# A change to a kernel

A Trainium2 kernel in raw Bass. Each change is traced through the code before it is run; then its result is given, and at the end why.

## The inputs

The reference program's inputs, by name, type and shape:

~~~text
L0_attn_a_u: float32 [2, 512, 256]
L0_attn_a_W_in: float32 [1288, 256]
L0_attn_a_conv_w: float32 [768, 1, 4]
L0_attn_a_conv_b: float32 [768]
L0_attn_a_dt_bias: float32 [8]
L0_attn_a_A_log: float32 [8]
L0_attn_a_D: float32 [8]
L0_attn_a_norm_w: float32 [512]
L0_attn_a_W_out: float32 [256, 512]
L0_attn_b_Wq: float32 [256, 256]
L0_attn_b_bq: float32 [256]
L0_attn_b_Wk: float32 [256, 256]
L0_attn_b_bk: float32 [256]
L0_attn_b_Wv: float32 [256, 256]
L0_attn_b_bv: float32 [256]
L0_attn_b_Wo: float32 [256, 256]
L0_attn_b_bo: float32 [256]
L0_attn_b_pk: float32 [1, 4, 256]
L0_attn_b_pv: float32 [1, 4, 256]
L0_ffn_Wr: float32 [256, 8]
L0_ffn_br: float32 [8]
L0_ffn_W1: float32 [256, 1024]
L0_ffn_b1: float32 [1024]
L0_ffn_W2: float32 [1024, 256]
L0_ffn_b2: float32 [256]
L0_ffn_A1: float32 [8, 16, 256]
L0_ffn_B1: float32 [8, 1024, 16]
L0_ffn_A2: float32 [8, 16, 1024]
L0_ffn_B2: float32 [8, 256, 16]
~~~

## The kernel

This version passes the check below. Parts that the changes do not touch are left out, as marked.

~~~python
import math
from contextlib import ExitStack
import concourse.bass as bass
from concourse import mybir
P = 128
BATCH, SEQ, DM = 2, 512, 256
TPB = SEQ // P
NT = BATCH * TPB
KD = DM // P
EPS = 1e-5
DI, DS, NH, HD, DCONV = 512, 128, 8, 64, 4
CD = DI + 2 * DS
CT = CD // P
IN_PROJ = DI + CD + NH
ET = DI // P
AH, AD, PRE, TOPK = 16, 16, 4, 64
SLOT = 32
QT = AH * SLOT // P
HPT = P // SLOT
SENT = -3.0e38
NEG = -1.0e30
GH = 4
YR, ER, NR = 4, 3, 4
DEPTH = 16
AIM = TOPK - DEPTH // 2
FAR = (DEPTH - 1.5) ** 2
SHIFT = 2.0
DIAG = P + PRE
NE, RK, FF = 8, 16, 1024
FT = FF // P
LORA = 2.0
F32 = mybir.dt.float32
BF16 = mybir.dt.bfloat16
I32 = mybir.dt.int32
U32 = mybir.dt.uint32
ALU = mybir.AluOpType
ACT = mybir.ActivationFunctionType
AX_X = mybir.AxisListType.X
RADD = bass.bass_isa.ReduceOp.add
C_CW, C_CB, C_NW, C_B1, C_BQ, C_BK = 0, 24, 30, 34, 42, 46
NCOL = 50
R_DTB, R_AL, R_D, R_BR, R_B2, R_BV, R_BO = 0, 8, 16, 24, 32, 288, 544
NROW = 800
class Tiles:
    pass
def place(nc, ctx):
    def sb(name, shape, dt=F32):
        return ctx.enter_context(nc.sbuf_tensor(name, shape, dt))
    T = Tiles()
    T.x = sb("x", [P, NT, DM])
    T.xn = sb("xn", [P, NT, DM])
    T.xnT = sb("xnT", [P, BATCH, KD, SEQ])
    T.ln_st = sb("ln_st", [P, NT, 6])
    T.ln_mv = sb("ln_mv", [P, NT, 2])
# ... lines 55 to 71 left out
    T.after = sb("after", [P, P])
# ... lines 73 to 80 left out
    T.ps = ctx.enter_context(nc.psum_tensor("ps", [P, 8, 512], F32))
    return T
def start_up(nc, T, d):
    with ExitStack() as ctx:
        s_load = ctx.enter_context(nc.semaphore("s_load"))
        s_zero = ctx.enter_context(nc.semaphore("s_zero"))
        s_const = ctx.enter_context(nc.semaphore("s_const"))
        s_nw = ctx.enter_context(nc.semaphore("s_nw"))
# ... lines 89 to 108 left out
            def _(sp):
                for dst, src in loads:
                    sp.dma_start(dst, src).then_inc(s_load, 16)
                sp.wait_ge(s_load, 16 * len(loads))
# ... lines 113 to 142 left out
            def _(dve):
                dve.wait_ge(s_load, 16 * len(loads))
                for e in range(ET):
                    dve.tensor_scalar(T.w_out[:, e, :], T.w_out[:, e, :], T.cols[:, C_NW + e:C_NW + e + 1], None,
                                      ALU.mult).then_inc(s_nw, 1)
                dve.wait_ge(s_nw, ET)
        with nc.Block() as block:
            @block.gpsimd
            def _(pool):
                for sem in (s_load, s_zero, s_const, s_nw):
                    pool.sem_clear(sem)
class Norm:
    def __init__(self, nc, ctx, T, tag):
        def sem(name):
            return ctx.enter_context(nc.semaphore(f"{tag}_{name}"))
        self.T = T
        self.stat = sem("stat")
        self.mean = sem("mean")
        self.var_eps = sem("var_eps")
        self.rstd = sem("rstd")
        self.normed = sem("normed")
        self.turned = sem("turned")
        self.ready = sem("ready")
# ... lines 166 to 178 left out
    def gpsimd(self, pool, b):
        T, lo, hi = self.T, b * TPB, (b + 1) * TPB
        pool.wait_ge(self.var_eps, b + 1)
        pool.tensor_tensor(T.ln_r[:, lo:hi], T.ln_ve[:, lo:hi], T.half[:, lo:hi], ALU.pow).then_inc(self.rstd, 1)
    def tensor(self, pe, b):
        T = self.T
        for t in range(TPB):
            pe.wait_ge(self.normed, b * TPB + t + 1)
            for k in range(KD):
                last = pe.transpose(T.ps[:, k, t * P:(t + 1) * P], T.xn[:, b * TPB + t, k * P:(k + 1) * P],
                                    T.ident[:, :])
        last.then_inc(self.turned, 1)
    def scalar(self, act, b):
        T = self.T
        act.wait_ge(self.turned, b + 1)
        act.activation(T.xnT[:, b, :, :], T.ps[:, 0:KD, :], ACT.Copy).then_inc(self.ready, 1)
def mamba(nc, T):
    with ExitStack() as ctx:
        def sb(name, shape, dt=F32):
            return ctx.enter_context(nc.sbuf_tensor("m_" + name, shape, dt))
        def sem(name):
            return ctx.enter_context(nc.semaphore("m_" + name))
        ps = T.ps
        acc = sb("acc", [P, 2, SEQ])
        xcT = sb("xcT", [P, CT, SEQ])
        zs = sb("zs", [P, TPB, DI])
        NS = TPB * NH
# ... lines 206 to 251 left out
        s_xd = sem("xd")
        s_y = sem("y")
        s_stp = sem("stp")
        s_state = sem("state")
# ... lines 256 to 266 left out
        def heads(ap):
            return ap.rearrange("p (h q) -> p h q", h=NH)
        def per_head(ap, n=HD):
            return ap.unsqueeze(2).to_broadcast([P, NH, n])
        @block.tensor
        def _(pe):
            for b in range(BATCH):
# ... lines 274 to 304 left out
                for c in range(TPB):
# ... lines 306 to 330 left out
                    for h in range(NH):
                        last = pe.matmul(ps[:, Y1, h * HD:(h + 1) * HD], mix[:, q, h, :],
                                         xh[:, q, h * HD:(h + 1) * HD], start=True, stop=True)
                    last.then_inc(s_y, 1)
                    if c < TPB - 1:
                        pe.wait_ge(s_xw, n + 1)
# ... lines 337 to 350 left out
                def silu(i):
                    act.wait_ge(s_conv, i + 1)
                    act.activation(xcT[:, i % CT, :], acc[:, i % 2, :], ACT.Silu).then_inc(s_silu, 1)
# ... lines 354 to 389 left out
        def _(pool):
            for b in range(BATCH):
# ... lines 392 to 395 left out
                for c in range(TPB):
# ... lines 397 to 407 left out
                    if c >= 2:
                        pool.wait_ge(s_stp, b * (TPB - 1) + c - 1)
                    elif b:
                        pool.wait_ge(s_stp, b * (TPB - 1))
                    pool.tensor_tensor(heads(xw[:, q, :]), heads(xh[:, q, :]), per_head(dw[:, c * NH:(c + 1) * NH]),
# ... lines 413 to 416 left out
        def _(dve):
            done = [0]
            def link(ins):
                done[0] += 1
                ins.then_inc(s_dve, 1)
                dve.wait_ge(s_dve, done[0])
            for b in range(BATCH):
                norm.vector(dve, b)
                for ct in range(CT):
                    i = b * CT + ct
                    dve.wait_ge(s_pre, i + 1)
                    for lag in range(1, DCONV):
                        w = T.cols[:, C_CW + 4 * ct + 3 - lag:C_CW + 4 * ct + 4 - lag]
                        ins = dve.scalar_tensor_tensor(acc[:, i % 2, lag:SEQ], ps[:, XB[i % 2], 0:SEQ - lag], w,
                                                       acc[:, i % 2, lag:SEQ], ALU.mult, ALU.add)
                        if lag < DCONV - 1:
                            link(ins)
                        else:
                            ins.then_inc(s_conv, 1)
                dve.wait_ge(s_dt, b + 1)
# ... lines 437 to 464 left out
                for c in range(TPB):
# ... lines 466 to 471 left out
                    if n >= 2:
                        dve.wait_ge(s_y, n - 1)
                    for h in range(NH):
                        ins = dve.scalar_tensor_tensor(mix[:, q, h, :], decay[:, q, h, :],
                                                       dts[:, c * NH + h:c * NH + h + 1], gm[:, q, :], ALU.mult,
                                                       ALU.mult)
                    ins.then_inc(s_mix, 1)
                    dve.wait_ge(s_y, n + 1)
                    dve.wait_ge(s_ex, b + 1)
                    dve.wait_ge(s_xd, n + 1)
# ... lines 482 to 487 left out
                    if n >= 2:
                        dve.wait_ge(s_ygTp, n - 1)
                    dve.tensor_tensor(yg[:, q, :], y[:, 2 if c else 0, :], zs[:, c, :], ALU.mult).then_inc(s_yg, 1)
                    if c < TPB - 1:
                        if c:
# ... lines 493 to 495 left out
                        if c:
                            dve.tensor_tensor(state[:, c % 2, :], st_dec[:, :], ps[:, STP, :],
                                              ALU.add).then_inc(s_state, 1)
                        else:
                            dve.tensor_copy(state[:, c % 2, :], ps[:, STP, :]).then_inc(s_state, 1)
                    dve.wait_ge(s_ssq, n + 1)
# ... lines 502 to 508 left out
def ffn(nc, T, tag, out=None):
    with ExitStack() as ctx:
        def sb(name, shape, dt=F32):
            return ctx.enter_context(nc.sbuf_tensor(f"{tag}_{name}", shape, dt))
        def sem(name):
            return ctx.enter_context(nc.semaphore(f"{tag}_{name}"))
        ps = T.ps
# ... lines 516 to 529 left out
        tm = sb("tm", [P, 2, 2, P])
        tmT = sb("tmT", [P, 2, SEQ])
        aT = sb("aT", [P, 2, FT, SEQ])
        t2 = sb("t2", [P, 2, 3, P])
        t2T = sb("t2T", [P, 2, P])
# ... lines 535 to 542 left out
        s_tmT = sem("tmT")
        s_h0 = sem("h0")
        s_g0 = sem("g0")
        s_h1 = sem("h1")
# ... lines 547 to 558 left out
        def by_rank(ap):
            return ap.rearrange("p (e r) -> p e r", e=NE)
        def per_rank(ap):
            return ap.unsqueeze(2).to_broadcast([P, NE, RK])
        @block.tensor
        def _(pe):
# ... lines 565 to 585 left out
                def second(f):
                    i = b * FT + f
                    pe.wait_ge(s_g0, i + 1)
                    pe.matmul(ps[:, HB[f % 4], :], T.b1l[:, f * P:(f + 1) * P], tmT[:, 1, :], start=False, stop=True,
                              skip_group_check=True).then_inc(s_h1, 1)
# ... lines 591 to 632 left out
                def gelu(f, s, ready, done):
                    i = b * FT + f
                    act.wait_ge(ready, i + 1)
                    act.activation(aT[:, s, f, :], ps[:, HB[f % 4], :], ACT.Gelu_apprx_tanh,
                                   bias=T.cols[:, C_B1 + f:C_B1 + f + 1]).then_inc(done, 1)
# ... lines 638 to 647 left out
        def _(pool):
            for b in range(BATCH):
                norm.gpsimd(pool, b)
# ... lines 651 to 653 left out
            def link(ins):
                done[0] += 1
                ins.then_inc(s_dve, 1)
                dve.wait_ge(s_dve, done[0])
# ... lines 658 to 708 left out
        def _(sp):
            if out is not None:
                for g in range(NT):
                    b, t = divmod(g, TPB)
                    sp.wait_ge(s_x, g + 1)
                    sp.dma_start(out[b, t * P:(t + 1) * P, :], T.x[:, g, :]).then_inc(s_out, 16)
                sp.wait_ge(s_out, 16 * NT)
def attention(nc, T):
    with ExitStack() as ctx:
        def sb(name, shape, dt=F32):
            return ctx.enter_context(nc.sbuf_tensor("a_" + name, shape, dt))
        def sem(name):
            return ctx.enter_context(nc.semaphore("a_" + name))
        ps = T.ps
        WMAX = SEQ + PRE
        ROUNDS = TOPK // 8
        VW = SLOT
        TAIL = GH * PRE
        qT = sb("qT", [P, QT, SEQ])
        kT = sb("kT", [P, QT, WMAX])
        v = sb("v", [P, TPB, AH, VW])
# ... lines 730 to 739 left out
        gain = sb("gain", [P, TPB, AH])
        y = sb("y", [P, YR, GH, WMAX])
        k_tok = y[:, 0, :, 0:SEQ]
        q_tok = y[:, 1, 0:2, 0:SEQ]
        prod = y[:, 1, 2, 0:SEQ]
        E = sb("E", [P, ER, GH, WMAX])
        ymax = sb("ymax", [P, YR, GH])
        nmax = sb("nmax", [P, NR, GH])
        junk = sb("junk", [P, 3, GH, WMAX], BF16)
        c0 = sb("c0", [P, 2, GH])
        c1 = sb("c1", [P, 2, GH])
        c2 = sb("c2", [P, 2, GH])
        w = sb("w", [P, 8, GH])
        off0 = sb("off0", [P, 2, GH])
        move = sb("move", [P, 2, GH])
        thr1 = sb("thr1", [P, 2, GH])
        thr2 = sb("thr2", [P, 2, GH])
        below = sb("below", [P, GH, WMAX])
        m16 = sb("m16", [P, 2, GH, DEPTH])
# ... lines 759 to 765 left out
        m8 = sb("m8", [P, ROUNDS, 8])
        prT = sb("prT", [P, 2, SEQ])
        tail = sb("tail", [P, 2, TAIL])
        tailT = sb("tailT", [TAIL, P])
# ... lines 770 to 792 left out
        s_sc = sem("sc")
        s_y = sem("y")
        s_nmax = sem("nmax")
        s_c0 = sem("c0")
        s_c1 = sem("c1")
        s_c2 = sem("c2")
        s_thr1 = sem("thr1")
        s_thr2 = sem("thr2")
        s_m16 = sem("m16")
        s_rank = sem("rank")
        s_flag = sem("flag")
        s_E = sem("E")
# ... lines 805 to 809 left out
        s_tailT = sem("tailT")
        s_ohT = sem("ohT")
        s_back = sem("back")
        s_vt = sem("vt")
        s_pv = sem("pv")
        s_on = sem("on")
        s_oTp = sem("oTp")
        s_oT = sem("oT")
        s_f = sem("f")
        s_x = sem("x")
        s_dve = sem("dve")
        s_pool = sem("pool")
        s_gen = sem("gen")
        s_ht = sem("ht")
        s_low = sem("low")
        block = ctx.enter_context(nc.Block())
        QB, VB = (2, 3, 4, 5), (6, 7)
        KTB, GB, QTB, QGB = (2, 3), (4, 5), (2, 3), (6, 7)
        SC, TB, HT, OB = (2, 4), (6, 7), 1, 0
        FB, FO = (2, 3), (4, 5)
        GPT = AH // GH
        GPB = TPB * GPT
        NG = BATCH * GPB
        LAG = 4
        def place_of(g):
            half, j = divmod(g % GPB, GPB // 2)
            return g // GPB, ((1, 2), (3, 0))[half][j % 2], j // 2 * GH
        def width(g):
            return (place_of(g)[1] + 1) * P + PRE
        def wide(i):
            return ps[:, SC[i % 2]:SC[i % 2] + 2, :].rearrange("p a c -> p (a c)")
        def steps(b):
            return range(b * GPB - 1, (b + 1) * GPB + LAG)
        def mine(b, g):
            return b * GPB <= g < (b + 1) * GPB
        @block.tensor
        def _(pe):
            def project(b):
                xT = T.xnT[:, b, :, :]
                norm.tensor(pe, b)
                pe.wait_ge(norm.ready, b + 1)
                for i in range(2 * QT):
                    wt, m = (T.wk, T.wq)[i // QT], i % QT
                    if i >= 4:
                        pe.wait_ge(s_qkT, b * 2 * QT + i - 3)
                    for k in range(KD):
                        last = pe.matmul(ps[:, QB[i % 4], :], wt[:, k, m * P:(m + 1) * P], xT[:, k, :], start=(k == 0),
                                         stop=(k == KD - 1))
                    last.then_inc(s_qk, 1)
                for t in range(TPB):
                    if t >= 2:
                        pe.wait_ge(s_vs, b * TPB + t - 1)
                    for k in range(KD):
                        last = pe.matmul(ps[:, VB[t % 2], 0:DM], xT[:, k, t * P:(t + 1) * P], T.wv[:, k, :],
                                         start=(k == 0), stop=(k == KD - 1))
                    last.then_inc(s_v, 1)
                pe.wait_ge(s_qkT, (b + 1) * 2 * QT)
            def moments(b):
                for j in range(TPB):
                    n = b * TPB + j
                    if j >= 2:
                        pe.wait_ge(s_ktok, n - 1)
                    for m in range(QT):
                        last = pe.transpose(ps[:, KTB[j % 2], m * P:(m + 1) * P], kT[:, m, j * P:(j + 1) * P],
                                            T.ident[:, :])
                    last.then_inc(s_kt, 1)
                pe.wait_ge(s_ktok, (b + 1) * TPB)
                for m in range(QT):
                    for j in range(TPB):
                        kt = k_tok[:, j, m * P:(m + 1) * P]
                        pe.matmul(ps[:, GB[0], m * P:(m + 1) * P], kt, kt, start=(j == 0), stop=(j == TPB - 1))
                    for j in range(TPB):
                        last = pe.matmul(ps[:, GB[1], m:m + 1], k_tok[:, j, m * P:(m + 1) * P], T.ones[:, 0:1],
                                         start=(j == 0), stop=(j == TPB - 1))
                last.then_inc(s_gram, 1)
                pe.wait_ge(s_vs, (b + 1) * TPB)
                for t in range(TPB):
                    n = b * TPB + t
                    if t >= 2:
                        pe.wait_ge(s_qtok, n - 1)
                    for m in range(QT):
                        last = pe.transpose(ps[:, QTB[t % 2], m * P:(m + 1) * P], qT[:, m, t * P:(t + 1) * P],
                                            T.ident[:, :])
                    last.then_inc(s_qt, 1)
                    pe.wait_ge(s_gm, b + 1)
                    if t:
                        pe.wait_ge(s_mom, n)
                    for m in range(QT):
                        q = qT[:, m, t * P:(t + 1) * P]
                        pe.matmul(ps[:, QGB[0], m * P:(m + 1) * P], q, gram[:, m, :], start=True, stop=True)
                        last = pe.matmul(ps[:, QGB[1], m * HPT:(m + 1) * HPT], q, k_sum[:, m, :], start=True, stop=True)
                    last.then_inc(s_qg, 1)
                pe.wait_ge(s_mom, (b + 1) * TPB)
                pe.wait_ge(s_one, 4)
                pe.wait_ge(s_vt, 16 * (b + 1) * (GH + 1))
            def scores(g, u):
                b, t, h0 = place_of(g)
                i, h = g * GH + u, h0 + u
                if i >= 2:
                    pe.wait_ge(s_y, i - 1)
                m, r = h // HPT, SLOT * (h % HPT)
                q = qT[r:r + AD, m, t * P:(t + 1) * P]
                out = wide(i)
                lo, top = t * P, min(width(g), SEQ)
                pe.matmul(out[:, 0:top], q, kT[r:r + AD, m, 0:top], start=True, stop=False, skip_group_check=True)
                last = pe.matmul(out[:, lo:top], T.ident_b[:, :], T.mask_b[:, 0:top - lo], start=False, stop=True,
                                 skip_group_check=True)
                if width(g) > SEQ:
                    pe.matmul(out[:, SEQ:WMAX], q, kT[r:r + AD, m, SEQ:WMAX], start=True, stop=False,
                              skip_group_check=True)
                    last = pe.matmul(out[:, SEQ:WMAX], T.ident_b[:, :], T.mask_b[:, P:DIAG], start=False, stop=True,
                                     skip_group_check=True)
                last.then_inc(s_sc, 1)
            def turn_tails(g):
                pe.wait_ge(s_tail, g + 1)
                if g:
                    pe.wait_ge(s_ohT, g)
                pe.transpose(ps[0:TAIL, HT, P:2 * P], tail[:, g % 2, :], T.ident[:, :]).then_inc(s_tt, 1)
            def turn(g, u):
                t, i = place_of(g)[1], g * GH + u
                if i >= 2:
                    pe.wait_ge(s_pT, i - 1)
                for j in range(t + 1):
                    last = pe.transpose(ps[:, TB[i % 2], j * P:(j + 1) * P], E[:, g % ER, u, j * P:(j + 1) * P],
                                        T.ident[:, :])
                last.then_inc(s_tp, 1)
            def values(g, u):
                b, t, h0 = place_of(g)
                i = g * GH + u
                pe.wait_ge(s_pT, i + 1)
                for j in range(t + 1):
                    last = pe.matmul(ps[u * SLOT:(u + 1) * SLOT, HT, 0:P], v[:, j, h0 + u, :],
                                     prT[:, i % 2, j * P:(j + 1) * P], start=(j == 0), stop=False,
                                     skip_group_check=True)
                last.then_inc(s_pv, 1)
                if u == GH - 1:
                    pe.matmul(ps[:, HT, 0:P], v_tail[:, t, h0:h0 + GH, :].rearrange("p h c -> p (h c)"), tailT[:, :],
                              start=False, stop=True, skip_group_check=True).then_inc(s_ht, 1)
            def turn_back(g):
                pe.wait_ge(s_ohT, g + 1)
                if g:
                    pe.wait_ge(s_on, g)
                pe.transpose(ps[:, OB, 0:P], ohT[:, :], T.ident[:, :]).then_inc(s_back, 1)
            def finish(n):
                pe.wait_ge(s_on, (n // TPB + 1) * GPB)
                if n % TPB >= 2:
                    pe.wait_ge(s_x, n - 1)
                for k in range(KD):
                    last = pe.transpose(ps[:, FB[n % 2], k * P:(k + 1) * P], o[:, n % TPB, k * P:(k + 1) * P],
                                        T.ident[:, :])
                last.then_inc(s_oTp, 1)
                pe.wait_ge(s_oT, n + 1)
                for k in range(KD):
                    last = pe.matmul(ps[:, FO[n % 2], 0:DM], oT[:, n % 2, k, :], T.wo[:, k, :], start=(k == 0),
                                     stop=(k == KD - 1))
                last.then_inc(s_f, 1)
            for b in range(BATCH):
                project(b)
                moments(b)
                for k in steps(b):
                    if mine(b, k + 1):
                        scores(k + 1, 0)
                        scores(k + 1, 1)
                    if mine(b, k - LAG):
                        g = k - LAG
                        turn_tails(g)
                        turn(g, 0)
                        for u in range(GH):
                            if u + 1 < GH:
                                turn(g, u + 1)
                            values(g, u)
                    if mine(b, k + 1):
                        for u in range(2, GH):
                            scores(k + 1, u)
                    if mine(b, k - LAG):
                        turn_back(k - LAG)
                for n in range(b * TPB, (b + 1) * TPB):
                    finish(n)
                pe.wait_ge(s_x, (b + 1) * TPB)
        @block.scalar
        def _(act):
            act.activation(bqs[:, :], T.cols[:, C_BQ:C_BQ + QT], ACT.Copy, scale=AD ** -0.5).then_inc(s_bqs, 1)
            act.wait_ge(s_bqs, 1)
            def project(b):
                norm.scalar(act, b)
                for i in range(2 * QT):
                    m = i % QT
                    act.wait_ge(s_qk, b * 2 * QT + i + 1)
                    if i >= QT:
                        ins = act.activation(qT[:, m, :], ps[:, QB[i % 4], :], ACT.Identity, bias=bqs[:, m:m + 1],
                                             scale=AD ** -0.5)
                    else:
                        ins = act.activation(kT[:, m, 0:SEQ], ps[:, QB[i % 4], :], ACT.Identity,
                                             bias=T.cols[:, C_BK + m:C_BK + m + 1])
                    ins.then_inc(s_qkT, 1)
            def moments(b):
                if b:
                    act.wait_ge(s_sel, b * GPB * GH)
                for j in range(TPB):
                    act.wait_ge(s_kt, b * TPB + j + 1)
                    act.activation(k_tok[:, j, :], ps[:, KTB[j % 2], :], ACT.Copy).then_inc(s_ktok, 1)
                for t in range(TPB):
                    act.wait_ge(s_qt, b * TPB + t + 1)
                    if t >= 2:
                        act.wait_ge(s_mom, b * TPB + t - 1)
                    act.activation(q_tok[:, t % 2, :], ps[:, QTB[t % 2], :], ACT.Copy).then_inc(s_qtok, 1)
                act.wait_ge(s_var, b + 1)
                act.activation(tmp[:, :, :], sd[:, :, :], ACT.Sqrt).then_inc(s_sd, 1)
            def count(g, n, bias, out, done, used):
                if g >= 2:
                    act.wait_ge(used, g - 1)
                if g:
                    act.wait_ge(done, g * GH)
                for u in range(GH):
                    if done is s_c0:
                        act.wait_ge(s_y, g * GH + u + 1)
                    act.activation(junk[:, n, u, 0:width(g)], y[:, g % YR, u, 0:width(g)], ACT.Sign, bias=bias[:, u:u + 1],
                                   scale=-1.0, accum_out=out[:, g % 2, u:u + 1]).then_inc(done, 1)
            def exponents(g):
                act.wait_ge(s_nmax, g + 1)
                if g >= ER:
                    act.wait_ge(s_tp, (g - ER + 1) * GH)
                for u in range(GH):
                    act.activation(E[:, g % ER, u, 0:width(g)], y[:, g % YR, u, 0:width(g)], ACT.Exp,
                                   bias=nmax[:, g % NR, u:u + 1]).then_inc(s_E, 1)
            def turn(g):
                t = place_of(g)[1]
                act.wait_ge(s_tt, g + 1)
                act.activation(tailT[:, :], ps[0:TAIL, HT, P:2 * P], ACT.Copy).then_inc(s_tailT, 1)
                for u in range(GH):
                    i = g * GH + u
                    act.wait_ge(s_tp, i + 1)
                    if i >= 2:
                        act.wait_ge(s_pv, i - 1)
                    act.activation(prT[:, i % 2, 0:(t + 1) * P], ps[:, TB[i % 2], 0:(t + 1) * P],
                                   ACT.Copy).then_inc(s_pT, 1)
            def take_heads(g):
                act.wait_ge(s_ht, g + 1)
                if g:
                    act.wait_ge(s_back, g)
                act.activation(ohT[:, :], ps[:, HT, 0:P], ACT.Copy).then_inc(s_ohT, 1)
            def turn_out(n):
                act.wait_ge(s_oTp, n + 1)
                act.activation(oT[:, n % 2, :, :], ps[:, FB[n % 2], 0:DM].rearrange("p (k t) -> p k t", k=KD),
                               ACT.Copy).then_inc(s_oT, 1)
            for b in range(BATCH):
                project(b)
                moments(b)
                act.wait_ge(s_thr0, b + 1)
                for k in steps(b):
                    if mine(b, k):
                        _, t, h0 = place_of(k)
                        count(k, 0, thr0[:, t, h0:h0 + GH], c0, s_c0, s_thr1)
                    if mine(b, k - 1):
                        act.wait_ge(s_thr1, k)
                        count(k - 1, 1, thr1[:, (k - 1) % 2, :], c1, s_c1, s_thr2)
                    if mine(b, k - 2):
                        exponents(k - 2)
                    if mine(b, k - LAG):
                        turn(k - LAG)
                    if mine(b, k - 2):
                        act.wait_ge(s_thr2, k - 1)
                        count(k - 2, 2, thr2[:, k % 2, :], c2, s_c2, s_rank)
                    if mine(b, k - LAG):
                        take_heads(k - LAG)
                for n in range(b * TPB, (b + 1) * TPB):
                    turn_out(n)
        @block.gpsimd
        def _(pool):
            done = [0]
            def link(ins):
                done[0] += 1
                ins.then_inc(s_pool, 1)
                pool.wait_ge(s_pool, done[0])
            pool.tensor_copy(kT[:, :, SEQ:WMAX], T.pre_k[:, :, :]).then_inc(s_one, 1)
            pool.memset(v[:, :, :, AD:AD + 1], 1.0).then_inc(s_one, 1)
            pool.memset(v[:, :, :, AD + 1:VW], 0.0).then_inc(s_one, 1)
            pool.memset(v_tail[:, :, :, :], 0.0).then_inc(s_one, 1)
            pool.wait_ge(s_one, 4)
            def first_thresholds(b):
                pool.wait_ge(s_mom, (b + 1) * TPB)
                if b:
                    pool.wait_ge(s_y, b * GPB * GH)
                    pool.wait_ge(s_c0, b * GPB * GH)
                link(pool.tensor_tensor(tmp[:, :, :], mom1[:, :, :], mom1[:, :, :], ALU.mult))
                link(pool.tensor_tensor(sd[:, :, :], mom2[:, :, :], tmp[:, :, :], ALU.subtract))
                pool.tensor_scalar(sd[:, :, :], sd[:, :, :], 1e-20, None, ALU.max).then_inc(s_var, 1)
                pool.wait_ge(s_sd, b + 1)
                pool.tensor_scalar(thr0[:, :, :], tmp[:, :, :], SHIFT, None, ALU.mult)
                pool.tensor_tensor(gain[:, :, :], tmp[:, :, :], T.tab[:, :, 1:2].to_broadcast([P, TPB, AH]), ALU.mult)
                link(pool.tensor_tensor(sd[:, :, :], tmp[:, :, :], T.tab[:, :, 0:1].to_broadcast([P, TPB, AH]),
                                        ALU.mult))
                pool.tensor_tensor(shift[:, :, :], sd[:, :, :], mom1[:, :, :], ALU.subtract).then_inc(s_thr0, 1)
            def newton(g):
                _, t, h0 = place_of(g)
                q = g % 2
                t0 = thr0[:, t, h0:h0 + GH]
                if g >= 2:
                    pool.wait_ge(s_c1, (g - 1) * GH)
                link(pool.tensor_scalar(off0[:, q, :], c0[:, q, :], float(2 * AIM - width(g)), None, ALU.add))
                link(pool.tensor_tensor(move[:, q, :], off0[:, q, :], gain[:, t, h0:h0 + GH], ALU.mult))
                pool.tensor_tensor(thr1[:, q, :], t0, move[:, q, :], ALU.add).then_inc(s_thr1, 1)
            def secant(g):
                q = g % 2
                off1, diff, square, far, rise, least, over, step = (w[:, i, :] for i in range(8))
                link(pool.tensor_scalar(off1, c1[:, q, :], float(2 * AIM - width(g)), None, ALU.add))
                pool.tensor_tensor(diff, off1, off0[:, q, :], ALU.subtract)
                link(pool.tensor_tensor(square, off1, off1, ALU.mult))
# ... lines 1118 to 1125 left out
                if g >= 2:
                    pool.wait_ge(s_c2, (g - 1) * GH)
                    pool.wait_ge(s_m16, (g - 1) * GH)
                pool.tensor_tensor(thr2[:, q, :], thr1[:, q, :], step, ALU.subtract).then_inc(s_thr2, 1)
            def spread_flags(g):
                t, q = place_of(g)[1], g % 2
                pool.wait_ge(s_rank, g + 1)
                if t * P + 1 + PRE <= TOPK:
                    pool.tensor_scalar(thr[:, q, 0, :], thr[:, q, 0, :], T.tab[:, t, 2:3], T.tab[:, t, 3:4], ALU.mult,
                                       ALU.add)
                    link(pool.tensor_scalar(bad[:, q, :], bad[:, q, :], T.tab[:, t, 2:3], None, ALU.mult))
                if g >= 2:
                    pool.wait_ge(s_sel, (g - 1) * GH)
                pool.partition_all_reduce(flags[:, q, :], bad[:, q, :], P, RADD).then_inc(s_flag, 1)
            for b in range(BATCH):
                norm.gpsimd(pool, b)
                first_thresholds(b)
                for k in steps(b):
                    if mine(b, k):
                        pool.wait_ge(s_y, (k + 1) * GH)
                        if k >= NR:
                            pool.wait_ge(s_E, (k - NR + 1) * GH)
                        pool.tensor_scalar(nmax[:, k % NR, :], ymax[:, k % YR, :], -1.0, None,
                                           ALU.mult).then_inc(s_nmax, 1)
                        pool.wait_ge(s_c0, (k + 1) * GH)
                        newton(k)
                    if mine(b, k - 1):
                        pool.wait_ge(s_c1, k * GH)
                        secant(k - 1)
                    if mine(b, k - 2):
                        spread_flags(k - 2)
        @block.vector
        def _(dve):
            done = [0]
            def signal(ins):
                done[0] += 1
                ins.then_inc(s_dve, 1)
            def link(ins):
                signal(ins)
                dve.wait_ge(s_dve, done[0])
            def moments(b):
                dve.wait_ge(s_gram, b + 1)
                dve.tensor_tensor(gram[:, :, :], ps[:, GB[0], :].rearrange("p (m c) -> p m c", m=QT),
                                  T.blocks[:, :].unsqueeze(1).to_broadcast([P, QT, P]), ALU.mult)
                dve.tensor_tensor(k_sum[:, :, :], ps[:, GB[1], 0:QT].unsqueeze(2).to_broadcast([P, QT, HPT]),
                                  T.blocks[:, 0:P:SLOT].unsqueeze(1).to_broadcast([P, QT, HPT]),
                                  ALU.mult).then_inc(s_gm, 1)
                if b:
                    dve.wait_ge(s_thr0, b)
                for t in range(TPB):
                    n = b * TPB + t
                    dve.wait_ge(s_qg, n + 1)
                    dve.wait_ge(s_qtok, n + 1)
                    dve.tensor_scalar(mom1[:, t, :], ps[:, QGB[1], 0:AH], 1.0 / SEQ, None, ALU.mult)
                    link(dve.scalar_tensor_tensor(prod[:, :], ps[:, QGB[0], :], 1.0 / SEQ, q_tok[:, t % 2, :],
                                                  ALU.mult, ALU.mult))
                    dve.tensor_reduce(mom2[:, t, :], prod[:, :].rearrange("p (h c) -> p h c", h=AH), AX_X,
                                      ALU.add).then_inc(s_mom, 1)
            def take_scores(g, u):
                b, t, h0 = place_of(g)
                dve.wait_ge(s_thr0, b + 1)
                if g >= YR and u == 0:
                    dve.wait_ge(s_E, (g - YR + 1) * GH)
                    dve.wait_ge(s_c2, (g - YR + 1) * GH)
                    dve.wait_ge(s_nmax, g - YR + 1)
                    dve.wait_ge(s_sel, (g - YR + 1) * GH)
                i = g * GH + u
                dve.wait_ge(s_sc, i + 1)
                dve.tensor_scalar(y[:, g % YR, u, 0:width(g)], wide(i)[:, 0:width(g)],
                                  shift[:, t, h0 + u:h0 + u + 1], None, ALU.add, ALU.max,
                                  accum_out=ymax[:, g % YR, u:u + 1]).then_inc(s_y, 1)
            def largest_below(g):
                q = g % 2
                dve.wait_ge(s_thr2, g + 1)
                if g >= 2:
                    dve.wait_ge(s_rank, g - 1)
                if g:
                    dve.wait_ge(s_m16, g * GH)
                for stage in range(4):
                    for u in range(GH):
                        yu, z = y[:, g % YR, u, 0:width(g)], below[:, u, 0:width(g)]
                        if stage:
                            dve.wait_ge(s_low, (g * 3 + stage - 1) * GH + u + 1)
                        if stage == 0:
                            dve.scalar_tensor_tensor(z, yu, thr2[:, q, u:u + 1], yu, ALU.is_lt,
                                                     ALU.mult).then_inc(s_low, 1)
                        elif stage == 1:
                            dve.max(m16[:, q, u, 0:8], z).then_inc(s_low, 1)
                        elif stage == 2:
                            dve.match_replace(z, m16[:, q, u, 0:8], z, SENT).then_inc(s_low, 1)
                        else:
                            dve.max(m16[:, q, u, 8:16], z).then_inc(s_m16, 1)
            def find_rank(g, stage):
                t, q = place_of(g)[1], g % 2
                shape = [P, GH, DEPTH - 1]
                if stage == 0:
                    dve.wait_ge(s_m16, (g + 1) * GH)
                    dve.wait_ge(s_c2, (g + 1) * GH)
                    ins = dve.tensor_tensor(place[:, :, :], rank[:, t, :].unsqueeze(1).to_broadcast(shape),
                                            c2[:, q, :].unsqueeze(2).to_broadcast(shape), ALU.is_equal)
                    signal(ins)
                dve.wait_ge(s_dve, done[0])
                if stage == 1:
                    for n in range(2):
                        ins = dve.tensor_tensor(picked[:, n, :, :], place[:, :, :], m16[:, q, :, n:n + DEPTH - 1],
                                                ALU.mult)
                    signal(ins)
                elif stage == 2:
                    if g >= 2:
                        dve.wait_ge(s_sel, (g - 1) * GH)
                        dve.wait_ge(s_flag, g - 1)
                    signal(dve.tensor_reduce(thr[:, q, :, :], picked[:, :, :, :], AX_X, ALU.add))
                elif stage == 3:
                    dve.scalar_tensor_tensor(bad[:, q, 0:GH], thr[:, q, 1, :], 0.0, thr[:, q, 0, :], ALU.max, ALU.is_ge,
                                             accum_out=bad[:, q, GH:GH + 1]).then_inc(s_rank, 1)
            def general(g, u):
                wd = width(g)
                yu = y[:, g % YR, u, 0:wd]
                dve.max(m8[:, 0, :], yu).then_inc(s_gen, 1)
                n = 1
                for r in range(ROUNDS):
                    dve.wait_ge(s_gen, n)
                    dve.match_replace(left[:, 0:wd], m8[:, r, :], yu if r == 0 else left[:, 0:wd],
                                      SENT).then_inc(s_gen, 1)
                    n += 1
                    dve.wait_ge(s_gen, n)
                    if r + 1 < ROUNDS:
                        dve.max(m8[:, r + 1, :], left[:, 0:wd]).then_inc(s_gen, 1)
                        n += 1
                dve.scalar_tensor_tensor(E[:, g % ER, u, 0:wd], left[:, 0:wd], SENT, E[:, g % ER, u, 0:wd],
                                         ALU.is_equal, ALU.mult).then_inc(s_gen, 1)
                dve.wait_ge(s_gen, n + 1)
                dve.sem_clear(s_gen)
            def probabilities(g):
                q, wd = g % 2, width(g)
                dve.wait_ge(s_flag, g + 1)
                dve.wait_ge(s_E, (g + 1) * GH)
                any_head = dve.value_load(flags[0:1, q, GH:GH + 1].bitcast(I32))
                with dve.If(any_head > 0):
                    for u in range(GH):
                        bad_head = dve.value_load(flags[0:1, q, u:u + 1].bitcast(I32))
                        with dve.If(bad_head > 0):
                            general(g, u)
                            dve.memset(thr[:, q, 0, u:u + 1], SENT)
                            dve.drain()
                for u in range(GH):
                    dve.scalar_tensor_tensor(E[:, g % ER, u, 0:wd], y[:, g % YR, u, 0:wd], thr[:, q, 0, u:u + 1],
                                             E[:, g % ER, u, 0:wd], ALU.is_ge, ALU.mult).then_inc(s_sel, 1)
            def take_tail(g):
                t = place_of(g)[1]
                dve.wait_ge(s_sel, (g + 1) * GH)
                if g >= 2:
                    dve.wait_ge(s_tt, g - 1)
                dve.tensor_copy(tail[:, g % 2, :].rearrange("p (h c) -> p h c", h=GH),
                                E[:, g % ER, :, (t + 1) * P:(t + 1) * P + PRE]).then_inc(s_tail, 1)
            def normalise(g):
                _, t, h0 = place_of(g)
                dve.wait_ge(s_back, g + 1)
                ov = ps[:, OB, 0:P].rearrange("p (h d) -> p h d", h=GH)
                link(dve.reciprocal(rinv[:, g % 2, :], ov[:, :, AD]))
                dve.tensor_tensor(o[:, t, h0 * AD:(h0 + GH) * AD].rearrange("p (h d) -> p h d", h=GH), ov[:, :, 0:AD],
                                  rinv[:, g % 2, :].unsqueeze(2).to_broadcast([P, GH, AD]), ALU.mult).then_inc(s_on, 1)
            def residual(n):
                if n:
                    dve.wait_ge(s_x, n)
                link(dve.tensor_tensor(xa[:, :], T.x[:, n, :], T.rows[:, R_BO:R_BO + DM], ALU.add))
                dve.wait_ge(s_f, n + 1)
                dve.tensor_tensor(T.x[:, n, :], ps[:, FO[n % 2], 0:DM], xa[:, :], ALU.add).then_inc(s_x, 1)
            for b in range(BATCH):
                norm.vector(dve, b)
                dve.wait_ge(s_one, 4)
                for t in range(TPB if b == 0 else 0):
                    link(dve.tensor_scalar(rank[:, t, :], T.iota16[:, 0:DEPTH - 1], 2.0,
                                           float((t + 1) * P + PRE - 2 * (TOPK - 1)), ALU.mult, ALU.add))
                for t in range(TPB):
                    dve.wait_ge(s_v, b * TPB + t + 1)
                    dve.tensor_tensor(v[:, t, :, 0:AD], ps[:, VB[t % 2], 0:DM].rearrange("p (h d) -> p h d", h=AH),
                                      T.rows[:, R_BV:R_BV + DM].rearrange("p (h d) -> p h d", h=AH),
                                      ALU.add).then_inc(s_vs, 1)
                moments(b)
                for k in steps(b):
                    if mine(b, k - 2):
                        largest_below(k - 2)
                    if mine(b, k - LAG - 1):
                        normalise(k - LAG - 1)
                    if mine(b, k - 3):
                        probabilities(k - 3)
                    for u in range(GH):
                        if mine(b, k - 2):
                            find_rank(k - 2, u)
                        if mine(b, k + 1):
                            take_scores(k + 1, u)
                    if mine(b, k - 3):
                        take_tail(k - 3)
                normalise((b + 1) * GPB - 1)
                for n in range(b * TPB, (b + 1) * TPB):
                    residual(n)
            dve.wait_ge(s_x, NT)
        @block.sync
        def _(sp):
            sp.wait_ge(s_one, 4)
            for b in range(BATCH):
                if b:
                    sp.wait_ge(s_ht, b * GPB)
                sp.wait_ge(s_vs, (b + 1) * TPB)
                for u in range(GH):
                    rows = slice(u * PRE, (u + 1) * PRE)
                    sp.dma_start(v_tail[rows, 0:TPB - 1, u:AH:GH, :], v[0:PRE, 1:TPB, u:AH:GH, :]).then_inc(s_vt, 16)
                sp.dma_start(v_tail[:, TPB - 1, :, :], T.pre_v).then_inc(s_vt, 16)
            sp.wait_ge(s_vt, 16 * BATCH * (GH + 1))
def hybrid_layer(nc, d, out):
    with ExitStack() as ctx:
        T = place(nc, ctx)
        with nc.sbuf_tensor("w_in", [P, KD, IN_PROJ], F32) as w_in, nc.sbuf_tensor("w_out", [P, ET, DM], F32) as w_out:
            T.w_in, T.w_out = w_in, w_out
            T.pre_v = d["pre_v"]
            start_up(nc, T, d)
            mamba(nc, T)
        ffn(nc, T, "f1")
        attention(nc, T)
        ffn(nc, T, "f2", out)
def prefix_values(pv):
    import numpy as np
    p = np.zeros((GH, PRE, AH // GH, GH, SLOT), pv.dtype)
    for u in range(GH):
        p[u, :, :, u, :AD] = pv.reshape(PRE, AH // GH, GH, AD)[:, :, u]
        p[u, :, :, u, AD] = 1
    return p.reshape(GH * PRE, AH, SLOT)
def threshold_table():
    import numpy as np
    def quantile(share):
        lo, hi = -8.0, 8.0
        for _ in range(60):
            mid = 0.5 * (lo + hi)
            if 0.5 * (1.0 + math.erf(mid / math.sqrt(2.0))) < share:
                lo = mid
            else:
                hi = mid
        return lo
    tab = np.zeros((P, TPB, 4), np.float32)
    for t in range(TPB):
        for p in range(P):
# ... lines 1368 to 1371 left out
            tab[p, t] = (SHIFT - z, -0.5 / (n * density), float(n > TOPK), 0.1 * NEG * (n <= TOPK))
    return tab
def kernel(**inputs):
    import numpy as np
# ... lines 1376 to 1378 left out
    def columns(v):
        return v.reshape(-1, P).T
    def slots(w):
        p = np.zeros((w.shape[0], AH, SLOT), w.dtype)
        p[:, :, :AD] = w.reshape(w.shape[0], AH, AD)
        return p.reshape(w.shape[0], AH * SLOT)
    cw = a["attn_a_conv_w"].reshape(CT, P, DCONV).transpose(1, 0, 2).reshape(P, CT * DCONV)
    bq, bk = (columns(slots(a[f"attn_b_{n}"][None])[0]) for n in ("bq", "bk"))
# ... lines 1387 to 1409 left out
    for name, v in host.items():
        v = np.ascontiguousarray(v)
        arrays[f"in_{name}"] = v
        d[name] = nc.dram_tensor(f"in_{name}", v.shape, mybir.dt.from_np(v.dtype), kind="ExternalInput").ap()
    out = nc.dram_tensor("out", (BATCH, SEQ, DM), F32, kind="ExternalOutput").ap()
    hybrid_layer(nc, d, out)
    r = run_bass_kernel_spmd(nc, [arrays], core_ids=[0])
    return r.results[0]["out"]
~~~

## The check

Each version is built for the chip and then run in the instruction-level simulator with its race detector on. The run must end, and the outputs must be finite and agree with the reference within bounds. A version can fail by a data race, a semaphore race, a deadlock, NaN or inf, wrong values, a read of memory that it has not written, or a refusal by the build. The simulator fills memory that was never written with NaN and refuses most reads of bytes that still belong to an earlier tile.

## Change 1, to the kernel above

~~~diff
--- before.py
+++ after.py
@@ -836,8 +836,10 @@
             return g // GPB, ((1, 2), (3, 0))[half][j % 2], j // 2 * GH
         def width(g):
             return (place_of(g)[1] + 1) * P + PRE
-        def wide(i):
-            return ps[:, SC[i % 2]:SC[i % 2] + 2, :].rearrange("p a c -> p (a c)")
+        def banks(g, u):
+            if width(g) <= SEQ:
+                return ps[:, SC[0] + u, :]
+            return ps[:, SC[u % 2]:SC[u % 2] + 2, :].rearrange("p a c -> p (a c)")
         def steps(b):
             return range(b * GPB - 1, (b + 1) * GPB + LAG)
         def mine(b, g):
@@ -904,12 +906,14 @@
                 pe.wait_ge(s_vt, 16 * (b + 1) * (GH + 1))
             def scores(g, u):
                 b, t, h0 = place_of(g)
-                i, h = g * GH + u, h0 + u
-                if i >= 2:
-                    pe.wait_ge(s_y, i - 1)
+                h = h0 + u
+                if width(g) > SEQ and u >= 2:
+                    pe.wait_ge(s_y, g * GH + u - 1)
+                elif g:
+                    pe.wait_ge(s_y, g * GH)
                 m, r = h // HPT, SLOT * (h % HPT)
                 q = qT[r:r + AD, m, t * P:(t + 1) * P]
-                out = wide(i)
+                out = banks(g, u)
                 lo, top = t * P, min(width(g), SEQ)
                 pe.matmul(out[:, 0:top], q, kT[r:r + AD, m, 0:top], start=True, stop=False, skip_group_check=True)
                 last = pe.matmul(out[:, lo:top], T.ident_b[:, :], T.mask_b[:, 0:top - lo], start=False, stop=True,
@@ -967,9 +971,9 @@
                 project(b)
                 moments(b)
                 for k in steps(b):
-                    if mine(b, k + 1):
-                        scores(k + 1, 0)
-                        scores(k + 1, 1)
+                    first = (GH if width(k + 1) <= SEQ else 2) if mine(b, k + 1) else 0
+                    for u in range(first):
+                        scores(k + 1, u)
                     if mine(b, k - LAG):
                         g = k - LAG
                         turn_tails(g)
@@ -979,7 +983,7 @@
                                 turn(g, u + 1)
                             values(g, u)
                     if mine(b, k + 1):
-                        for u in range(2, GH):
+                        for u in range(first, GH):
                             scores(k + 1, u)
                     if mine(b, k - LAG):
                         turn_back(k - LAG)
@@ -1057,6 +1061,9 @@
                 moments(b)
                 act.wait_ge(s_thr0, b + 1)
                 for k in steps(b):
+                    if mine(b, k - 2):
+                        act.wait_ge(s_thr2, k - 1)
+                        count(k - 2, 2, thr2[:, k % 2, :], c2, s_c2, s_rank)
                     if mine(b, k):
                         _, t, h0 = place_of(k)
                         count(k, 0, thr0[:, t, h0:h0 + GH], c0, s_c0, s_thr1)
@@ -1067,9 +1074,6 @@
                         exponents(k - 2)
                     if mine(b, k - LAG):
                         turn(k - LAG)
-                    if mine(b, k - 2):
-                        act.wait_ge(s_thr2, k - 1)
-                        count(k - 2, 2, thr2[:, k % 2, :], c2, s_c2, s_rank)
                     if mine(b, k - LAG):
                         take_heads(k - LAG)
                 for n in range(b * TPB, (b + 1) * TPB):
@@ -1191,7 +1195,7 @@
                     dve.wait_ge(s_sel, (g - YR + 1) * GH)
                 i = g * GH + u
                 dve.wait_ge(s_sc, i + 1)
-                dve.tensor_scalar(y[:, g % YR, u, 0:width(g)], wide(i)[:, 0:width(g)],
+                dve.tensor_scalar(y[:, g % YR, u, 0:width(g)], banks(g, u)[:, 0:width(g)],
                                   shift[:, t, h0 + u:h0 + u + 1], None, ALU.add, ALU.max,
                                   accum_out=ymax[:, g % YR, u:u + 1]).then_inc(s_y, 1)
             def largest_below(g):
@@ -1306,15 +1310,18 @@
                 for k in steps(b):
                     if mine(b, k - 2):
                         largest_below(k - 2)
+                    if mine(b, k + 1):
+                        take_scores(k + 1, 0)
+                        take_scores(k + 1, 1)
                     if mine(b, k - LAG - 1):
                         normalise(k - LAG - 1)
                     if mine(b, k - 3):
                         probabilities(k - 3)
-                    for u in range(GH):
+                    for stage in range(4):
                         if mine(b, k - 2):
-                            find_rank(k - 2, u)
-                        if mine(b, k + 1):
-                            take_scores(k + 1, u)
+                            find_rank(k - 2, stage)
+                        if mine(b, k + 1) and stage in (1, 2):
+                            take_scores(k + 1, stage + 1)
                     if mine(b, k - 3):
                         take_tail(k - 3)
                 normalise((b + 1) * GPB - 1)
~~~

### Trace

1. The diff, hunk by hunk.
   - `wide(i)` becomes `banks(g, u)`. A group with `width(g) <= SEQ` gets one bank, `SC[0] + u` (PSUM banks 2 to 5). Otherwise it gets two banks, chosen by `SC[u % 2]`.
   - `scores`: the wait on `s_y` changes from per head to per group, except for heads 2 and 3 of a wide group, and the output goes to `banks(g, u)`.
   - PE loop: `first` is 4, 2 or 0 heads before the turns; the rest follow them.
   - ACT loop: `count(k - 2, 2, ...)` with its `s_thr2` wait moves from after `turn` to the head of the step. It touches `junk` slot 2, `c2` and `s_c2`.
   - `take_scores` reads `banks(g, u)`.
   - DVE loop: `take_scores(k + 1, 0)` and `(k + 1, 1)` move ahead of `normalise` and `probabilities`. Heads 2 and 3 come after `find_rank` stages 1 and 2.

2. Shapes and banks. `place_of` gives t = 1,2,1,2,1,2,1,2,3,0,3,0,3,0,3,0 over a batch. `width` is 132, 260, 388 or 516 for t = 0..3, so only t = 3 is wide. A narrow head u uses bank 2 + u, at most 388 fp32 columns, inside one 512-column bank. A wide head uses banks 2-3 or 4-5. The slice `ps[:, 2 + u, :]` is [P, 512], and `out[:, 0:top]` with `top = width(g)` fits. In the wide case the columns 512 to 515 lie in the second bank, as a separate matmul. HT is bank 1, OB bank 0 and TB banks 6 and 7, so there is no overlap. The views of `banks(g, u)` go only to PE and DVE, which is legal.

3. Do two writers of one score bank meet an unread score? For `g >= 1` a narrow head, or a wide head with u < 2, runs `pe.wait_ge(s_y, g * GH)`. `s_y` counts one per `take_scores`, so all four heads of group g - 1 have been read. For a wide group with u = 2 the wait is `g * GH + 1`, meaning head 0 has been read out of banks 2-3; u = 3 waits for `g * GH + 2`, head 1. The bank reuse is ordered.

4. Group 0 has no `s_y` wait. Who touched banks 2 to 5 before? `moments` used QTB (2,3) and GB (4,5), and PE ends it with `pe.wait_ge(s_mom, (b + 1) * TPB)`. DVE increments `s_mom` only after its waits on `s_qtok`, which is ACT's last read of QTB, and after its reads of GB. That closes batch 0. For batch 1, g = 16 waits for 64 on `s_y`, and the earlier `pe.wait_ge(s_x, (b + 1) * TPB)` covers FB and FO.

5. ACT order at step k. `count(k - 2, 2)` first waits `s_thr2 >= k - 1`, which is Pool's `secant(k - 2)` in Pool step k - 1. That needs `s_c1` up to group k - 2, from ACT step k - 1, and `s_c0` up to group k - 1, also from ACT step k - 1. Both precede the new position. At k = 2 the wait is `s_thr2 >= 1`: `secant(0)` runs at Pool step 1 after `s_c1 >= 4`, produced by ACT step 1. The `used` wait is `s_rank >= g - 1` for g >= 2, produced by an earlier DVE step. No circle arises from the ACT move alone. Its `junk` slot is 2, which only this count writes, and `act.wait_ge(done, g * GH)` orders reuse.

6. DVE order. `take_scores(g, 0)` contains, for `g >= YR` with YR = 4:
   `dve.wait_ge(s_E, (g - YR + 1) * GH)`, then `s_c2`, `s_nmax`, and
   `dve.wait_ge(s_sel, (g - YR + 1) * GH)`.
   The y slot is `g % YR`, so group g reuses the slot of group g - 4, whose last reader is `probabilities(g - 4)`. The increment of `s_sel` stands in `probabilities`: `ALU.is_ge, ALU.mult).then_inc(s_sel, 1)`, four times per group. Is that increment still ahead of the wait on the DVE queue?

7. The loop by hand, batch 0.
   - k = -1: `take_scores(0, 0..3)`; g < 4, no slot waits.
   - k = 0: `take_scores(1, ...)`. k = 1: `take_scores(2, ...)`.
   - k = 2: `largest_below(0)`, then `take_scores(3, 0)` and `(3, 1)`. 3 < YR, so no slot waits. `find_rank(0, 0..3)` follows, with heads 2 and 3 between.
   - k = 3: `largest_below(1)`, then `take_scores(4, 0)`. Here g = 4 and u = 0, so the waits are `s_E >= 4`, `s_c2 >= 4`, `s_nmax >= 1`, `s_sel >= 4`.
   At that point `s_sel` has had no increment. The first `probabilities` call is `probabilities(0)`, since `mine(b, k - 3)` first holds at k = 3, and it now stands after the two `take_scores` calls in the same step.

8. Could the first three waits also matter? `s_E >= 4` comes from `exponents(0)` at ACT step 2, `s_c2 >= 4` from `count(0, 2)` at ACT step 2, and `s_nmax >= 1` from Pool step 0. They are met. `s_sel >= 4` is the one that stays open.

9. Could something else raise `s_sel`? Its other printed uses are waits: ACT `moments` for b = 1, Pool `spread_flags`, DVE `find_rank` and `take_tail`. `general` increments `s_gen`, and the only printed increment of `s_sel` is in `probabilities`, on the DVE. `secant` has lines left out on the Pool queue; no printed line points to an increment there. The Trainium skill's PSUM page states that ScalarE, VectorE and GpSimdE queues are strict FIFO, so `probabilities(0)` cannot pass the blocked wait ahead of it. The DVE waits on its own later instruction.

10. In the version before, the order in step k = 3 was `normalise`, `probabilities(0)`, then `take_scores(4, 0)` inside the u loop, so `s_sel` reached 4 first. The wait itself is untouched by the diff; only its place moved. The general term confirms it: at every step k >= 3 within a batch with group k + 1, the wait asks for `(k - 2) * 4`, which includes `probabilities(k - 3)` of that very step.

11. What the others do then. PE issues group 4's scores, narrow with t = 1, after `s_y >= 16`, and goes on until a wait on tails. ACT at step 4 waits for `s_y` of group 4 in `count(4, 0)`. Pool at step 3 waits in `spread_flags(1)` for `s_rank >= 2`, which needs `find_rank(1)` on the blocked DVE. Nobody can free the DVE.

12. Does another fault come before? Up to k = 2 the orders of steps 3 to 5 hold. `y` slots 0 to 3 are written for the first time, each by one group. `c2` and `thr2` alternate by parity with their waits intact. The PSUM views are legal and written before `s_sc` signals the DVE. Nothing precedes the stall.

13. Weighing: bank reuse, the ACT reorder and the operands close. The moved `take_scores(k + 1, 0)` waits on `s_sel` from a `probabilities` call queued behind it, at k = 3 with `s_sel` at 0 against 4, on every schedule. The forecast is a deadlock in attention, batch 0, group 4.

Verdict before the run: it deadlocks (chance of passing: 2 in 100).

### Result

The version deadlocked.

~~~text
DeadlockException: Deadlock detected!
simulate(): machine quiescent with 53 timeline(s) still parked — deadlock:
  core 0 I-14972: parked on SemWait { wait: SyncWait { sync_type: semaphore, id: 229, ant_name: Some("a_ht"), wait_mode: sem_ge_imm, wait_value: Some(16), wait_reg: None }, receive_overhead_ns: 0 }
  core 0 I-2362: parked on SemWait { wait: SyncWait { sync_type: semaphore, id: 200, ant_name: Some("a_y"), wait_mode: sem_ge_imm, wait_value: Some(20), wait_reg: None }, receive_overhead_ns: 29 }
~~~

## Trying a fix

Step 7 found the fault. The two lines printed, of 53, are downstream: a_y at 20 is PE's wait before group 5's scores, short of group 4's four reads; a_ht at 16 is the sync queue's wait for batch 0. probabilities(k - 3) must precede take_scores(k + 1, 0).

~~~diff
--- before.py
+++ after.py
@@ -1311,4 +1311,6 @@
                     if mine(b, k - 2):
                         largest_below(k - 2)
+                    if mine(b, k - 3):
+                        probabilities(k - 3)
                     if mine(b, k + 1):
                         take_scores(k + 1, 0)
@@ -1316,6 +1318,4 @@
                     if mine(b, k - LAG - 1):
                         normalise(k - LAG - 1)
-                    if mine(b, k - 3):
-                        probabilities(k - 3)
                     for stage in range(4):
                         if mine(b, k - 2):
~~~

At k = 3 probabilities(0) brings s_sel to 4 before group 4 asks for it, and each later step supplies its own (k - 2) * 4. Its waits on s_flag and s_E are met by Pool and ACT work of step k - 1. The new risk is normalise behind the score reads: PE needs its s_on only in turn_back, after all scores of the step, so no circle forms. Bank reuse and the ACT order remain ordered; a hidden race is the smaller risk. Chance of passing: 92 in 100.

The patched version passed the check.

The run bears out that the patched order removes the circular wait; the patched version was not run on a chip. It cures the fault and gives up only the lead of heads 0 and 1 over `probabilities`; they stay ahead of `normalise`. The patch also puts `probabilities` ahead of `normalise`; the score reads of heads 0 and 1 stood ahead of it in change 1 already. In the forecast, "each later step supplies its own" is false: at k = 15 to 18 batch 0 has supplied it. So is "only in turn_back": `finish` waits on `s_on` too, after the loop.

## Why change 1 failed

An in-order engine cannot wait on an increment that it issues later. The order of the calls comes from the DVE loop, and the Trainium skill calls the VectorE queue strict FIFO. Before the change, `probabilities(k - 3)` stood ahead of every `take_scores` call of its step, which protected the reuse wait on `s_sel`. The same program would hang on a chip by that rule; not run.

The trace in hindsight. The forecast was right. Steps 6 to 9 decided it, by the true cause.

Step 10 is false in "at every step k >= 3 within a batch": at k = 15 to 18 batch 1 scores groups 16 to 19, and the last `probabilities` calls they need (12 to 15) ran in batch 0. Its "`normalise`, `probabilities(0)`" at k = 3 is also wrong, since `mine(b, k - LAG - 1)` fails there.

Step 11 is false in "goes on until a wait on tails": PE's step 4 runs `scores(5, 0)` before `turn_tails(0)`, and parks on `s_y`.

Step 12 is false in "written for the first time": `moments` has already written `k_tok`, `q_tok` and `prod`, which are views of `y` slots 0 and 1. The deadlock does not rest on that.

Step 9 left `secant` partly open. The runs fit no increment of `s_sel` there: the version before the patch stopped, and the patched version, which moves only `probabilities`, passed.

To carry over. When a call moves earlier on an in-order engine, take each wait it carries, buffer-reuse waits included, at the first trip where it is active. Check that the increments it needs are not issued later on that same engine, nor on another engine that first waits for a later instruction of this one. If they are, keep the call where it was, move the call that issues them ahead too, or, for a reuse wait, give the ring another slot.
